# A change to a kernel

A Trainium2 kernel in raw Bass. Each change is traced through the code before it is run; then its result is given, and at the end why.

## The inputs

The reference program's inputs, by name, type and shape:

~~~text
L0_attn_x: float32 [4, 1024, 128]
L0_attn_in_proj_w: float32 [2, 512, 128]
L0_attn_conv_w: float32 [2, 256, 4]
L0_attn_conv_b: float32 [2, 256]
L0_attn_x_proj_w: float32 [2, 40, 256]
L0_attn_dt_proj_w: float32 [2, 256, 8]
L0_attn_dt_proj_b: float32 [2, 256]
L0_attn_A_log: float32 [2, 256, 16]
L0_attn_D: float32 [2, 256]
L0_attn_out_proj_w: float32 [2, 128, 256]
L0_ffn_Wq: float32 [16, 128, 64]
L0_ffn_Wk: float32 [16, 128, 64]
L0_ffn_Wv: float32 [16, 8, 128, 64]
L0_ffn_Wo: float32 [16, 8, 64, 128]
L0_ffn_Wsel_v: float32 [16, 8, 128]
L0_ffn_Wsel_o: float32 [16, 8, 128]
L0_ffn_ln1_g: float32 [128]
L0_ffn_ln1_b: float32 [128]
L0_ffn_ln2_g: float32 [128]
L0_ffn_ln2_b: float32 [128]
L0_ffn_W1: float32 [128, 512]
L0_ffn_b1: float32 [512]
L0_ffn_W2: float32 [512, 128]
L0_ffn_b2: float32 [128]
L1_attn_Wqkv: float32 [384, 128]
L1_attn_Wo: float32 [128, 128]
L1_attn_log_xi: float32 [16]
L1_attn_pi_gate_logit: float32 [16]
L1_attn_e_gate_logit: float32 [16]
L1_ffn_ln1_g: float32 [128]
L1_ffn_ln1_b: float32 [128]
L1_ffn_ln2_g: float32 [128]
L1_ffn_ln2_b: float32 [128]
L1_ffn_wq: float32 [128, 128]
L1_ffn_bq: float32 [128]
L1_ffn_wk: float32 [128, 128]
L1_ffn_bk: float32 [128]
L1_ffn_wv: float32 [128, 128]
L1_ffn_bv: float32 [128]
L1_ffn_wo: float32 [128, 128]
L1_ffn_bo: float32 [128]
L1_ffn_gate_w: float32 [128, 8]
L1_ffn_gate_b: float32 [8]
L1_ffn_w1: float32 [8, 128, 512]
L1_ffn_b1: float32 [8, 512]
L1_ffn_w2: float32 [8, 512, 128]
L1_ffn_b2: float32 [8, 128]
~~~

## The kernel

This version passes the check below. Parts that the changes do not touch are left out, as marked.

~~~python
import numpy as np
import concourse.bass as bass
from concourse import mybir
from contextlib import ExitStack
F32 = mybir.dt.float32
BF16 = mybir.dt.bfloat16
U32, I32 = mybir.dt.uint32, mybir.dt.int32
ALU = mybir.AluOpType
ACT = mybir.ActivationFunctionType
AX = mybir.AxisListType
NB = 4
L = 1024
# ... lines 13 to 25 left out
class Ring:
    def __init__(self, nc, ctx, name, slots, steps, place=None):
# ... lines 28 to 31 left out
        self.turn, held = {}, [0] * len(slots)
# ... lines 33 to 35 left out
    def ap(self, step):
        return self.slots[self.q[step]]
    def empty(self, e, step):
        if self.turn[step] > 1:
            e.wait_ge(self.read[self.q[step]], self.turn[step] - 1)
    def filled(self, e, step):
        e.wait_ge(self.full[self.q[step]], self.turn[step])
    def taken(self, e, step):
        e.wait_ge(self.read[self.q[step]], self.turn[step])
    def fill(self, step):
        return self.full[self.q[step]], 1
    def take(self, step):
        return self.read[self.q[step]], 1
class Pairs:
# ... lines 50 to 52 left out
        self.q, self.place, self.before, self.reader, self.turn = {}, {}, {}, {}, {}
        at, count, seen = 0, {"v": 0, "s": 0}, [{"v": 0, "s": 0} for _ in range(n)]
        banks = PS[:, 0:512 * n].rearrange("p (b n) -> p b n", b=n)
        for k, (step, apart, reader) in enumerate(uses):
# ... lines 57 to 72 left out
    def half(self, step, h):
        return self.q[step][0][:, h, :] if len(self.q[step]) == 1 else self.q[step][h][:, 0, :]
    def ap(self, step):
        return self.q[step]
    def empty(self, e, step):
        for reader, count in self.before[step].items():
            if count:
                e.wait_ge(self.read[reader], count)
    def filled(self, e, step):
        e.wait_ge(self.full, self.place[step])
    def taken(self, e, step):
        e.wait_ge(self.read[self.reader[step]], self.turn[step])
    def fill(self, step):
        return self.full, 1
    def take(self, step):
        return self.read[self.reader[step]], 1
# ... lines 89 to 108 left out
        self.ps = ctx.enter_context(nc.psum_tensor("ps", [128, 4096], F32))
        self.ident = sb("ident", [128, 128])
# ... lines 111 to 114 left out
        self.X = sb("X", [128, NB * NT, D])
# ... lines 116 to 140 left out
class Mamba:
    NS = 16
    LAG = 2
    NCS = 5
    def __init__(self, nc, ctx, room, c, W):
# ... lines 146 to 173 left out
        self.steps, place = self.order()
# ... lines 175 to 177 left out
        PS = c.ps
# ... lines 179 to 232 left out
    def order(self):
        out, place, N, units = [], {}, len(self.items), 2 * self.NS
# ... lines 235 to 255 left out
        for step, slot in self.first():
# ... lines 257 to 283 left out
        for step in (("gate", N - 1, 1), ("post", N - 1), ("post_t", N - 1)):
# ... lines 285 to 306 left out
        S = self.rs[:, :, at]
# ... lines 308 to 338 left out
        for step in self.steps:
# ... lines 340 to 363 left out
    def tensor(self, pe):
# ... lines 365 to 367 left out
        for step in self.steps:
# ... lines 369 to 442 left out
            elif kind == "post":
                l, Z = self.items[n][1], self.ZS[n % 2]
# ... lines 445 to 456 left out
    def scalar(self, s):
# ... lines 458 to 460 left out
        s.activation(c.identb[:, :], c.ident[:, :], ACT.Copy).then_inc(c.identb_done, 1)
        for step in self.steps:
# ... lines 463 to 471 left out
            elif kind == "setup":
                s.wait_ge(self.sel_in, 16)
                s.activation(self.sel[:, :, :], self.T[:, 0:self.NS].unsqueeze(2).to_broadcast([128, self.NS, 128]),
                             ACT.Copy).then_inc(self.sel_done, 1)
                s.wait_ge(self.weights_in, 16 * 7)
                for l in range(2):
                    for h in range(2):
                        s.activation(self.dd[:, l, h, :], c.ident[:, :], ACT.Copy, scale=self.w_d[:, l, h:h + 1]).then_inc(self.dd_done, 1)
                s.activation(self.w_a[:, :, :, :], self.w_a[:, :, :, :], ACT.Exp).then_inc(self.a_done, 1)
                s.wait_ge(self.a_done, 1)
                s.activation(self.w_a[:, :, :, :], self.w_a[:, :, :, :], ACT.Copy, scale=-1.0).then_inc(self.a_done, 1)
                s.wait_ge(self.a_done, 2)
            elif kind == "rows_t":
# ... lines 485 to 487 left out
                s.activation(self.xt(self.items[n][0])[:, 3:L + 3], r.ap(fill), ACT.Copy).then_inc(*r.take(fill))
            elif kind == "in_t":
# ... lines 490 to 496 left out
                if h < 2:
                    s.activation(self.XC[n % 2][:, h, :], ps, ACT.Identity,
                                 bias=self.w_cb[:, l, h:h + 1]).then_inc(*r.take(fill))
                else:
                    s.activation(self.ZS[n % 2][:, h - 2, :], ps, ACT.Copy).then_inc(*r.take(fill))
# ... lines 502 to 507 left out
            elif kind == "bc_t":
# ... lines 509 to 518 left out
                s.activation(self.BC[n % 2][:, :], ps, ACT.Copy).then_inc(self.bc_hi, 1)
            elif kind == "bc_mid":
                r.taken(s, ("bc", n))
                s.activation(self.BC[n % 2][32:64, :], self.T[32:64, :], ACT.Copy)
                s.activation(self.BC[n % 2][64:128, :], self.T[64:128, :], ACT.Copy).then_inc(self.bc_mid, 1)
            elif kind == "bc_lo":
                s.wait_ge(self.bc_res, n + 1)
                s.activation(self.BC[n % 2][64:128, :], self.T[64:128, :], ACT.Copy).then_inc(self.bc_ready, 1)
            elif kind == "dt_t":
# ... lines 528 to 533 left out
                s.activation(self.R[h][:, :], ps, ACT.Relu, bias=self.w_db[:, l, h:h + 1]).then_inc(*r.take(fill))
# ... lines 535 to 540 left out
            elif kind == "soft_t":
                h, fill = step[2], ("soft", n, step[2])
                r.filled(s, fill)
                if n > 0:
                    kept, in_psum, _ = self.last_units(n - 1, h)
                    s.wait_ge(self.exp_done, self.exps[kept])
                    r.filled(s, self.slot(in_psum))
                s.wait_ge(self.u_done, 2 * n + h + 1)
                s.activation(self.DT[:, h, :], r.ap(fill), ACT.Copy).then_inc(*r.take(fill))
            elif kind == "exp":
# ... lines 551 to 557 left out
                else:
                    if n >= 4:
                        r.taken(s, self.slot(n - 4))
                    s.activation(self.DA[n % 4][:, :], self.DT[:, h, :], ACT.Exp,
                                 scale=scale).then_inc(self.exp_done, 1)
            elif kind == "post_t" and self.items[n][1] == 0:
                fill = "post", n
                r.filled(s, fill)
                s.activation(self.xt(self.items[n][0])[:, 3:L + 3], r.ap(fill), ACT.Copy).then_inc(*r.take(fill))
        c.own_count_a = own.n
    def vector(self, v):
        c, r = self.c, self.r
        own = Own(v, c.own_v)
        for step in self.steps:
# ... lines 572 to 586 left out
            elif kind == "bc_t":
# ... lines 588 to 593 left out
                v.tensor_tensor(self.T, r.ap(fill), self.BC[n % 2][:, :], ALU.subtract).then_inc(*r.take(fill))
# ... lines 595 to 612 left out
            elif kind == "scan":
                HH, place = self.HH[n % 4][:, :], r.ap(self.slot(n))
# ... lines 615 to 618 left out
                else:
                    v.wait_ge(self.mult_done, self.n("mult", n))
                    v.wait_ge(self.exp_done, self.exps[n])
# ... lines 622 to 624 left out
                ins.then_inc(*r.take(self.slot(n)))
            elif kind == "gate":
                h, Z = step[2], self.ZS[n % 2]
                v.wait_ge(self.silu_done, 2 * (n + 1))
                v.wait_ge(self.sum_done, 2 * self.NS * n + self.NS * (h + 1))
                v.tensor_tensor(Z[:, h, :], self.PY, Z[:, h, :], ALU.mult).then_inc(self.gated, 1)
            elif kind == "post_t" and self.items[n][1] == 1:
                Xb, fill = flat(c.batch(self.items[n][0])), ("post", n)
                r.filled(v, fill)
                v.tensor_tensor(Xb, Xb, r.ap(fill), ALU.add).then_inc(*r.take(fill))
# ... lines 635 to 644 left out
        for step in self.steps:
# ... lines 646 to 673 left out
    S = lambda i: c.rs[:, i, at]
# ... lines 675 to 705 left out
class SwitchHead:
# ... lines 707 to 709 left out
    def __init__(self, nc, ctx, room, c, W):
        self.c, self.W = c, W
        keep = lambda name, shape, dt=F32: ctx.enter_context(nc.sbuf_tensor(name, shape, dt))
# ... lines 713 to 718 left out
        c.pieces = nc.dram_tensor("n_pieces", (2, 2, 96, L), BF16, kind="Internal").ap()
# ... lines 720 to 733 left out
        self.OR = [sb(f"OR{u}", [128, 2, 512]) for u in range(2)]
# ... lines 735 to 738 left out
        self.MX, self.MB = sb("MX", [128, 2, 32]), sb("MB", [128, 2, 8])
        self.MR = sb("MR", [128, 2, 32])
# ... lines 741 to 754 left out
        self.WF1, self.WF2 = WF[:, 0:512], WF[:, 512:1024].rearrange("p (f n) -> p f n", f=4)
        self.f = flat(self.XN[:, :, :])
        self.GTF = WF[:, 0:L]
        tile = lambda u: flat(c.Y[:, u * NT:(u + 1) * NT, :])
        self.Y0, self.Y1, self.RT = tile(0), tile(1), self.TG[:, 0:2, :].rearrange("p a n -> p (a n)")
        self.CSN = tile(2), tile(3)
# ... lines 761 to 768 stand in the diff
        norms = [s for s in self.steps if s[0] in ("norm", "f_ln1", "f_ln2", "d_norm")]
# ... lines 770 to 776 stand in the diff
        self.og_in = [ctx.enter_context(nc.semaphore(f"s_og_in{u}")) for u in range(self.NG)]
    def order(self):
        out = []
        self.out = out
        out.extend([("weights_q", 0, 0), ("weights_v", 0, 0)])
        rows, vs = self.rows(), chain(*(self.v(k) for k in range(1, 8 * NB)))
        for _ in self.norm_pieces("norm", 0):
            pass
        out.extend([("consts", 0), ("rows", 0), ("gate", 0, 0)])
        self.qk(0, 0)
        out.extend([("swap", 0, 0, 0), ("rope", 0, 0, 0), ("top_a", 0, 0, 0), ("top_b", 0, 0, 0)])
        self.qk(0, 1)
        out.extend([("swap", 0, 0, 1), ("rope", 0, 0, 1), ("top_c", 0, 0, 0), ("top_d", 0, 0, 0), ("gv_store", 0), ("gates_of", 0, 0),
                    ("gates_first", 0)])
        next(rows)
        out.append(("max", *self.of_tile(0)))
        for t, _ in enumerate(self.v(0)):
            if t == 1:
                out.append(("join", *self.of_tile(0)))
            elif t == 2:
                out.append(("most", *self.of_tile(0)))
            elif t == 3:
                next(rows)
                out.extend(("exp", *self.of_tile(0), h) for h in range(2))
                out.append(("max", *self.of_tile(1)))
# ... lines 802 to 808 stand in the diff
        for m in range(2, 64 * NB + self.GATED + 2):
            b = m // 64
            if b < NB and m % 64 == (0 if b else 2):
                ahead = chain(self.prelude(b + 1) if b + 1 < NB else self.tables(), self.ffn(b - 1) if b > 0 else iter(()),
                              self.decay() if b + 1 == NB else iter(()))
            if m % 64 == 56:
                for _ in ahead:
                    pass
            self.turn(m, rows, vs, first if m < 10 else ahead)
# ... lines 818 to 823 left out
    def turn(self, m, rows, vs, ahead):
        out, (b, j), d, N = self.out, self.pair(m // 8), m % 8, 64 * NB
        part = lambda late: ((m - late) // 4, (m - late) % 4)
        due = lambda late: 0 <= m - late < N
        tile = lambda late: self.of_tile(m - late)
        if b < NB:
            if d == 0:
                if m // 8 + 1 < 8 * NB:
                    out.append(("gates_of", *self.pair(m // 8 + 1)))
            if d == 3 and m > 8:
# ... lines 834 to 839 stand in the diff
            out.append(("over", *half(6)))
        if k == 1 and due(5):
            out.append(("gather", *half(5)))
        if d in (3, 5) and b < NB and m // 8 + 1 < 8 * NB:
            out.append(("swap", *self.pair(m // 8 + 1), d // 2 - 1))
        if m < 7:
            next(ahead)
        if due(self.GATED):
            h, e = part(self.GATED)
            out.append(("gated", *self.of_half(h), e))
        if due(self.GATED + 1):
            h, e = part(self.GATED + 1)
            out.append(("onto", *self.of_half(h), e))
        if due(0):
# ... lines 854 to 867 stand in the diff
            out.append(("scale", *half(6)))
        if due(self.GATED + 1) and part(self.GATED + 1)[1] == 3:
            out.append(("collect", *self.of_half(part(self.GATED + 1)[0])))
# ... lines 871 to 880 stand in the diff
            next(ahead, None)
        if d in (2, 4):
            self.qk(m // 8 + 1, d // 2 - 1)
        if m < 4:
            next(ahead)
        if due(self.GATED - 2):
            h, e = part(self.GATED - 2)
            out.append(("gate_in", *self.of_half(h), e))
# ... lines 889 to 894 left out
    def gate_pieces(self, b, r):
        self.out.append(("gate_t", b, r))
        yield
    def gates_first(self):
        out = self.out
        out.append(("gate", 0, 1))
# ... lines 901 to 907 left out
        out.extend([("gate_store", 0), ("out_weights", 0, 0)])
        yield
    def prelude(self, b):
# ... lines 911 to 914 left out
        for r in range(2):
            out.append(("gate", b, r))
# ... lines 917 to 922 left out
        out.extend([("gate_store", b), ("gv_store", b)])
        yield
    def qk(self, k, side):
# ... lines 926 to 942 left out
    def of_tile(self, g):
        return *self.pair(g // 8), g % 8
    def tables(self):
        for step in (("load",), ("em",), ("slope", 0), ("slope", 1), ("angle",), ("turns", 0), ("rest", 0), ("clamp", 0),
                     ("turns", 1), ("rest", 1), ("clamp", 1), ("sine",), ("sign",), ("stripe", 0), ("stripe", 1)):
# ... lines 948 to 1002 left out
    def tile(self, b, j, t):
        return 64 * b + 8 * j + t
# ... lines 1005 to 1008 left out
    def sync(self, sp):
# ... lines 1010 to 1015 left out
        for step in self.steps:
# ... lines 1017 to 1039 left out
            elif kind == "sums":
                k = self.half(*step[1:])
                sp.wait_ge(self.exp_done, 8 * (k + 1))
# ... lines 1043 to 1057 left out
            elif kind == "over":
# ... lines 1059 to 1062 left out
                if k > 1:
                    sp.wait_ge(self.ot_done, k - 1)
# ... lines 1065 to 1068 left out
            elif kind == "gv_store":
                if b > 1:
                    sp.wait_ge(self.gvj_in, 16 * (8 * (b - 1) - 1))
# ... lines 1072 to 1074 left out
            elif kind == "weights_q":
# ... lines 1076 to 1078 left out
                sp.dma_start(self.WQ[:, :, :], W["s_qk"][:, :, step[2], :]).then_inc(self.wq_in, 16)
            elif kind == "weights_v":
# ... lines 1081 to 1083 left out
                sp.dma_start(self.WV[:, :], W["s_v"][:, 1024 * j:1024 * (j + 1)]).then_inc(self.wv_in, 16)
            elif kind == "gates_of":
                j = step[2]
                k = self.turns(b, j)
                if k:
# ... lines 1089 to 1091 left out
                    sp.dma_start(self.GVJ[j % 2][:, :, :].rearrange("p t e -> p (t e)"),
                                 self.gv_d[b % 2, :, j, :]).then_inc(self.gvj_in, 16)
            elif kind == "swap":
                k = n("qk", *step[1:])
                sp.wait_ge(self.raw_done, k)
                if k > 1:
                    sp.wait_ge(self.rope_done, k - 1)
# ... lines 1099 to 1140 left out
            elif kind == "d_load":
                sp.wait_ge(self.values_done, 64 * NB)
# ... lines 1143 to 1158 left out
    def half(self, b, j, q):
        return 2 * self.turns(b, j) + q
    def of_half(self, h):
        return h // 16, h // 2 % 8, h % 2
    def tops(self, b):
        return 1 + 4 * b
    def tensor(self, pe):
        c, r, n = self.c, self.r, self.n
        for step in self.steps:
# ... lines 1168 to 1189 left out
            elif kind == "gate_t":
# ... lines 1191 to 1194 left out
                r.empty(pe, step)
                for t in range(4):
                    at = 512 * j + 128 * t if b == 0 else 256 * t + 128
                    ins = pe.transpose(ps[:, t * 128:(t + 1) * 128], self.f[:, at:at + 128], c.ident[:, :])
                ins.then_inc(*r.fill(step))
            elif kind == "qk":
                pe.wait_ge(self.wq_in, 16 * (self.turns(b, j) + 1))
                r.taken(pe, ("rows", b))
                r.empty(pe, step)
# ... lines 1204 to 1206 left out
            elif kind == "v":
                t = step[3]
                pe.wait_ge(self.wv_in, 16 * (self.turns(b, j) + 1))
                r.empty(pe, step)
# ... lines 1211 to 1214 left out
            elif kind == "row" and step[4] == 0:
                t, QF, two = step[3], self.QF[self.turns(b, j) % 2], (step, (*step[:4], 1))
                pe.wait_ge(self.rope_done, 2 * (self.turns(b, j) + 1))
                for x in two:
                    r.empty(pe, x)
                for a in range(4):
                    for x in range(4):
                        for h in range(2):
                            hs, at = slice(64 * h, 64 * h + 64), 128 * t + 32 * a
                            keys = QF[hs, 1, :].rearrange("p (k x n) -> p k x n", x=4, n=32)[:, :, x, :]
                            place = r.ap(two[h])[32 * x:32 * x + 32, 256 * a:256 * a + 256]
                            ins = pe.matmul(place.rearrange("p (k n) -> p k n", n=32), QF[hs, 0, at:at + 32], keys,
                                            start=True, stop=True)
                            if a == x == 3:
                                ins.then_inc(*r.fill(two[h]))
            elif kind == "join":
# ... lines 1231 to 1255 stand in the diff
            elif kind == "onto":
                q, e = step[3:]
                pe.wait_ge(self.wo_in, 16 * (self.turns(b, j) + 1))
                x = 4 * self.half(b, j, q) + e
                pe.wait_ge(self.og_done, x + 1)
                if e == 0:
                    pe.wait_ge(self.outt_done, self.half(b, j, q))
                for i in range(2):
                    ins = pe.matmul(self.Z, self.WO[j % 2][:, 2 * e + i, :], self.OG[x % self.NG][:, i, :],
                                    start=e == i == 0, stop=e == 3 and i == 1)
                ins.then_inc(self.onto_done, 1)
            elif kind == "f_t":
                at = self.part(step)
                pe.wait_ge(self.outt_done, 16 * (b + 1) - (at.stop < NT))
                r.empty(pe, step)
                for t in range(at.stop - at.start):
                    x = (at.start + t) * 128
                    ins = pe.transpose(ps[:, t * 128:(t + 1) * 128], self.OUTT[b % 2][:, x:x + 128], c.ident[:, :])
                ins.then_inc(*r.fill(step))
            elif kind == "f_rows":
                pe.wait_ge(self.aff_done, 2 * b + 1 + (b == NB - 1 and j > 1))
                r.empty(pe, step)
                for t in range(2):
                    ins = pe.transpose(ps[:, t * 128:(t + 1) * 128], self.XN[:, 2 * j + t, :], c.ident[:, :])
                ins.then_inc(*r.fill(step))
            elif kind == "f_up":
                pe.wait_ge(self.wf_in, 32 * (b + 1))
                r.taken(pe, ("f_rows", b, j))
                r.empty(pe, step)
# ... lines 1285 to 1288 left out
            elif kind == "f_down":
                r.taken(pe, ("f_up", b, j))
                r.empty(pe, step)
# ... lines 1292 to 1296 left out
            elif kind == "d_rows":
                pe.wait_ge(self.ln_out, self.ln(("d_norm", 0)))
                r.empty(pe, step)
# ... lines 1300 to 1316 left out
    def scalar(self, s):
        c, r, n = self.c, self.r, self.n
        for step in self.steps:
# ... lines 1320 to 1324 left out
            elif kind in ("norm_out", "f_ln1_out", "f_ln2_out", "d_norm_out"):
# ... lines 1326 to 1329 left out
                if kind == "norm_out" and b > 0:
                    r.filled(s, ("gate_t", b - 1, 1))
# ... lines 1332 to 1340 left out
            elif kind == "rows":
                r.filled(s, step)
                s.activation(self.xt(b), ps, ACT.Copy).then_inc(*r.take(step))
            elif kind == "gate":
# ... lines 1345 to 1348 left out
                elif j == 1:
                    r.filled(s, ("gate_t", b, 0))
                s.activation(self.f, ps, ACT.Sigmoid).then_inc(*r.take(step))
            elif kind == "gate_t":
# ... lines 1353 to 1355 left out
                s.activation(self.GTF[:, 512 * j:512 * j + 512], ps[:, 0:512], ACT.Copy).then_inc(*r.take(step))
            elif kind == "qk":
# ... lines 1358 to 1360 left out
                    s.wait_ge(self.swap_in, 64 * (k - 1))
                s.activation(self.YV, ps, ACT.Copy, scale=1.0 if step[3] else 0.125).then_inc(self.raw_done, 1)
            elif kind == "row":
                x = self.head(step)
                r.filled(s, step)
                if x >= self.NP:
# ... lines 1367 to 1381 stand in the diff
                    P, at = self.P[x % self.NP][:, 256 * a:256 * a + 256], 8 * (g % 4) + 4 * h + a
                    ins = s.activation(P, P, ACT.Exp, bias=self.MB[:, g % 2, 4 * h + a:4 * h + a + 1],
# ... lines 1384 to 1394 stand in the diff
            elif kind == "f_up":
                r.filled(s, step)
                if b < NB - 1 and j > 0:
                    r.filled(s, ("f_down", b, j - 1))
                elif j > 1:
                    r.filled(s, ("f_down", b, j - 2))
# ... lines 1401 to 1403 left out
                ins.then_inc(*r.take(step))
            elif kind == "t_em":
                s.wait_ge(self.t_in, 16 * 6)
                dr = self.dr
                s.activation(c.EM[:, :, :], self.Y0[:, 0:768].rearrange("p (a b) -> p a b", a=6), ACT.Copy)
# ... lines 1409 to 1415 left out
            elif kind == "d_rows":
                r.filled(s, step)
                r.filled(s, ("v", 2, 7, 7))
                s.activation(self.xt(0), ps, ACT.Copy).then_inc(*r.take(step))
            elif kind == "d_hi":
# ... lines 1421 to 1425 left out
                s.activation(self.GT[:, 0, :], self.RT, ACT.Copy).then_inc(self.d_hi, 1)
            elif kind == "d_mid":
                s.wait_ge(self.d_res, 2 * j + 1)
                s.activation(self.GT[:, 1, :], self.Y0, ACT.Copy).then_inc(self.d_mid, 1)
            elif kind == "d_lo":
# ... lines 1431 to 1433 left out
                s.activation(self.GT[:, 2, :], self.Y0, ACT.Copy).then_inc(self.d_lo, 1)
    def vector(self, v):
# ... lines 1436 to 1439 left out
        for step in self.steps:
# ... lines 1441 to 1461 left out
            elif kind in ("top_a", "top_b", "top_c", "top_d") and self.narrow(b, j):
# ... lines 1463 to 1469 left out
                v.tensor_reduce(self.M1[:, :], groups(src), AX.X, ALU.max).then_inc(*own.up())
                own.wait()
                v.tensor_tensor(groups(dst), groups(src), bcast(self.M1[:, :], 8), ALU.is_equal).then_inc(self.top_v, 1)
            elif kind in ("top_a", "top_b", "top_c", "top_d"):
# ... lines 1474 to 1480 left out
                if kind in ("top_a", "top_c"):
                    own.wait()
                    v.tensor_reduce(M1, groups(src), AX.X, ALU.max).then_inc(*own.up())
# ... lines 1484 to 1487 left out
                else:
                    own.wait()
                    v.tensor_reduce(M1, groups(T), AX.X, ALU.max).then_inc(*own.up())
# ... lines 1491 to 1508 left out
            elif kind == "qk":
                k = n(*step)
                v.wait_ge(self.raw_done, k)
                if k > 1:
                    v.wait_ge(self.rope_done, k - 1)
                v.scalar_tensor_tensor(self.TA[:, 0, :], ps, 1.0 if step[3] else 0.125, self.CS[:, 0, :],
                                       ALU.mult, ALU.mult).then_inc(*r.take(step))
            elif kind == "v":
                t, u, k = step[3], j % 2, self.turns(b, j)
                r.filled(v, step)
                if t == 0:
                    v.wait_ge(self.gvj_in, 16 * k)
                    if k > 1:
                        v.wait_ge(self.values_done, 8 * (k - 1))
                if n(*step) > 1:
                    v.wait_ge(self.v_done, n(*step) - 1)
                gate = self.GVJ[u][:, t, :].rearrange("p (h e) -> p h e", h=2).unsqueeze(2).to_broadcast([128, 2, 64, 8])
                four = lambda x: x.rearrange("p (h q e) -> p h q e", h=2, e=8)
                v.tensor_tensor(four(self.VP), four(ps), gate, ALU.mult).then_inc(*r.take(step))
            elif kind == "max":
                g = self.tile(*step[1:])
                v.wait_ge(self.mx_zero, 2)
                if g > 1:
                    v.wait_ge(self.flipped, g - 1)
                for h in range(2):
                    x = self.head((*step, h))
                    r.taken(v, ("row", *step[1:], h))
                    ins = v.tensor_reduce(self.MX[:, g % 2, 4 * h:4 * h + 4],
                                          self.P[x % self.NP][:, :].rearrange("p (a k) -> p a k", a=4), AX.X, ALU.max)
                ins.then_inc(self.mx_done, 1)
            elif kind == "join":
# ... lines 1540 to 1547 stand in the diff
                v.wait_ge(self.exp_done, x + 1)
                if g == 0:
                    v.wait_ge(self.top_done, 1)
                elif g > 1:
                    v.wait_ge(self.values_done, g - 1)
                v.transpose(self.PT[g % 2][:, step[4], :], self.P[x % self.NP][:, :]).then_inc(self.pt_done, 1)
            elif kind == "recip":
                k = self.half(*step[1:])
                v.wait_ge(self.su_in, 16 * (k + 1))
                v.tensor_reduce(self.SR[:, 0, :], self.SG[:, :, :].rearrange("p x e -> p e x"), AX.X, ALU.add).then_inc(self.recip_done, 1)
# ... lines 1558 to 1563 left out
            elif kind == "collect":
# ... lines 1565 to 1567 left out
                if j == 0:
                    if b > 1:
                        r.filled(v, ("f_t", b - 2))
                    v.tensor_copy(half, self.Z).then_inc(self.outt_done, 1)
                else:
                    v.wait_ge(self.outt_done, k - 1)
                    v.tensor_tensor(half, half, self.Z, ALU.add).then_inc(self.outt_done, 1)
            elif kind == "f_t":
# ... lines 1576 to 1578 left out
                v.tensor_tensor(half, half, ps[:, 0:half.shape[1]], ALU.add).then_inc(*r.take(step))
            elif kind == "f_down":
                y = flat(self.XN[:, 2 * j:2 * j + 2, :])
                r.filled(v, step)
                v.tensor_tensor(y, y, ps[:, 0:256], ALU.add).then_inc(*r.take(step))
            elif kind in ("t_slope", "t_angle", "t_turns", "t_rest", "t_clamp", "t_sign", "t_stripe"):
                self.table(v, own, kind, j)
            elif kind == "d_qk":
# ... lines 1587 to 1592 left out
                v.tensor_tensor(self.RT, ps, self.CSN[0], ALU.mult).then_inc(*r.take(step))
            elif kind == "d_qk2":
# ... lines 1595 to 1598 left out
                v.tensor_tensor(self.Y0, ps, self.CSN[1], ALU.mult).then_inc(*r.take(step))
            elif kind == "d_v":
                r.filled(v, step)
                v.wait_ge(c.pieces_out, 64)
                v.tensor_copy(self.Y1, ps).then_inc(*r.take(step))
# ... lines 1604 to 1671 left out
    def affine(self, e, own, kind, b, *p):
        at = self.part((kind, b, *p))
        X, row = self.XN[:, at, :], lambda i: self.lnp[:, i, :].unsqueeze(1).to_broadcast([128, at.stop - at.start, 128])
        if kind == "f_b2":
            for q in (at.stop // 2 - 2, at.stop // 2 - 1):
                self.r.taken(e, ("f_down", b, q))
            e.tensor_tensor(X, X, row(4), ALU.add).then_inc(self.b2_done, 1)
# ... lines 1679 to 1681 left out
        e.tensor_tensor(X, X, row(g), ALU.mult).then_inc(*own.up())
        own.wait()
        e.tensor_tensor(X, X, row(g + 1), ALU.add).then_inc(*((self.aff_done, 1) if kind == "f_aff" else own.up()))
        if kind == "f_end":
            own.wait()
            rows = self.c.batch(b)[:, at, :]
            e.tensor_tensor(rows, rows, X, ALU.add).then_inc(self.aff_done, 1)
# ... lines 1689 to 1721 left out
    def gpsimd(self, g):
        n = self.n
        self.own_p = own = Own(g, self.c.own_g)
        g.memset(self.MX[:, :, :], 0.0).then_inc(self.mx_zero, 1)
        g.memset(self.MR[:, :, :], 0.0).then_inc(self.mx_zero, 1)
# ... lines 1727 to 1729 left out
        for step in self.steps:
# ... lines 1731 to 1734 left out
            elif step[0] == "rope":
                qk = ("qk", *step[1:])
                k = n(*qk)
# ... lines 1738 to 1740 left out
                self.r.taken(g, qk)
                p = self.turns(step[1], step[2])
                if p > 1:
                    for h in range(2):
                        self.r.filled(g, ("row", *self.pair(p - 2), 7, h))
                g.tensor_tensor(self.QF[p % 2][:, step[3], :], self.TA[:, 0, :], self.TA[:, 1, :],
                                ALU.add).then_inc(self.rope_done, 1)
            elif step[0] == "gated":
# ... lines 1749 to 1752 left out
                g.wait_ge(self.ot_done, k + 1)
                g.tensor_tensor(OG, OG, self.OT[k % 2][:, :].unsqueeze(1).to_broadcast([128, 2, 512]), ALU.mult).then_inc(self.og_done, 1)
            elif step[0] == "d_qk2":
                self.r.taken(g, ("d_qk", *step[1:]))
                self.r.taken(g, step)
# ... lines 1758 to 1766 left out
            elif step[0] == "v":
                t, V = step[3], self.V[step[2] % 2]
                VP = self.VP.rearrange("p (h q e) -> p h q e", h=2, e=8)
                self.r.taken(g, step)
                if t == 0 and self.turns(*step[1:3]) > 1:
                    g.wait_ge(self.values_done, 8 * (self.turns(*step[1:3]) - 1))
                g.tensor_tensor(VP[:, :, :, 0:4], VP[:, :, :, 0:4], VP[:, :, :, 4:8], ALU.add).then_inc(*own.up())
                own.wait()
                g.tensor_tensor(VP[:, :, :, 0:2], VP[:, :, :, 0:2], VP[:, :, :, 2:4], ALU.add).then_inc(*own.up())
                own.wait()
                g.tensor_tensor(V[:, :, t, :], VP[:, :, :, 0], VP[:, :, :, 1], ALU.add).then_inc(self.v_done, 1)
# ... lines 1778 to 1784 stand in the diff
                                ALU.mult).then_inc(self.ot_done, 1)
class NarrowAttentions:
    S, N = 2 * NB, 4 * NB
    LEAD = 12
    def __init__(self, nc, ctx, room, c, W):
        self.c, self.W = c, W
# ... lines 1791 to 1798 left out
        self.half = sb("half", [128, NT])
        self.OC, self.RS = sb("OC", [128, 512]), sb("RS", [128, 16])
        self.MX, self.MM = sb("MX", [128, 2, 2, 4, 8]), sb("MM", [128, 64])
        self.MT, self.M3, self.MR = sb("MT", [32, 128]), sb("M3", [32, 3, 128], BF16), sb("MR", [32, 128])
# ... lines 1803 to 1816 left out
        engine = {"rows": "s", "qk2": "v", "v": "v", "row": "v", "max_t": "s", "col": "s", "finish": "v",
                  "out_t": "s", "out": "v"}
        who = lambda s: ("v" if s[1] < NB else "s") if s[0] == "qk" else engine[s[0]]
        self.r = Pairs(nc, ctx, "n_psum", c.ps, 7, [(s, s[0] in ("row", "col"), who(s)) for s in self.steps if s[0] in engine or s[0] == "qk"])
        self.last_col = {s[1]: s for s in self.steps if s[0] == "col"}
        self.last_row = {(s[1], s[2] // 2): s for s in self.steps if s[0] == "row"}
# ... lines 1823 to 1827 left out
        for name in ("consts_in", "zero_g", "va0_done", "half_done", "ln_chain", "ln_out", "gain_done", "own_gain", "f_done",
                     "lo_done", "res_done", "mx_done", "mm_done", "m_in", "m_s",
# ... lines 1830 to 1863 left out
        for step in ((kind + "_sums", s, 0), (kind + "_sums", s, 1), (kind, s)):
# ... lines 1865 to 1874 left out
        pieces, before = ("max_t", "max_parts"), None
# ... lines 1876 to 1888 left out
    def order(self):
# ... lines 1890 to 1900 left out
        for n in range(self.N):
# ... lines 1902 to 1907 left out
            for i, step in enumerate(cols):
# ... lines 1909 to 1913 left out
                if i % half == 0:
                    k, rows = 2 * n + i // half, 0
                    due = count[k + 1] - (self.LEAD if k + 1 < 2 * self.N else 0) + (self.LEAD if k + 2 < 2 * self.N else 0)
                first, place = True, self.has_values(n, i, step)
# ... lines 1918 to 1942 left out
    def spread(self, side, gone, pieces, i, steps):
# ... lines 1944 to 1966 left out
    def sync(self, sp):
        W, r = self.W, self.r
        for step in self.steps:
# ... lines 1970 to 1986 left out
            elif kind == "max_parts":
                h = step[2]
                sp.wait_ge(self.m_s, 2 * n + h + 1)
                for i in range(3):
                    for hh in range(2):
                        row = 64 * hh + self.base(n) + i
# ... lines 1993 to 1996 left out
    def tensor(self, pe):
        c, r = self.c, self.r
        for step in self.steps:
# ... lines 2000 to 2027 left out
            elif kind == "max_t":
# ... lines 2029 to 2031 left out
                pe.transpose(ps[0:32, 0:128], self.MM[:, 32 * h:32 * h + 32], c.ident[:, :]).then_inc(*r.fill(step))
# ... lines 2033 to 2055 left out
    def row(self, pe, step, ps):
# ... lines 2057 to 2087 left out
    def values(self, pe, step):
# ... lines 2089 to 2110 left out
        ins.then_inc(self.values_done, 1)
    def scalar(self, s):
        c, r, n_ = self.c, self.r, self.n
        scale = float(np.float32(1.0) / np.sqrt(np.float32(8.0)))
        for step in self.steps:
            kind, n = step[0], step[1]
            ps = r.ap(step) if step in r.q else None
            if kind == "rows":
# ... lines 2119 to 2121 left out
                s.activation(self.XT, ps, ACT.Copy).then_inc(*r.take(step))
            elif kind == "qk" and n >= NB:
# ... lines 2124 to 2126 left out
                s.activation(self.F, ps, ACT.Identity, bias=self.bqk[:, step[2]:step[2] + 1]).then_inc(*r.take(step))
            elif kind == "max_t":
# ... lines 2129 to 2132 left out
                s.activation(self.MT[:, :], ps[0:32, 0:128], ACT.Copy, scale=-1.0).then_inc(*r.take(step))
            elif kind == "col":
# ... lines 2135 to 2138 left out
                if k >= 3:
                    s.wait_ge(self.values_done, k - 2)
# ... lines 2141 to 2144 left out
                ins.then_inc(*r.take(step))
            elif kind == "copy":
                k = n_(*step)
                s.wait_ge(self.values_done, 8 * k)
                if k > 1:
                    r.filled(s, ("finish", (k - 2) // 4, (k - 2) % 4))
                s.activation(self.OC[:, :], self.OB, ACT.Copy).then_inc(self.oc_done, 1)
            elif kind == "out_t":
# ... lines 2153 to 2155 left out
                s.activation(self.OT, ps, ACT.Copy).then_inc(*r.take(step))
    def vector(self, v):
# ... lines 2158 to 2160 left out
        v.memset(self.MX[:, 1, :, :, :], -3e38).then_inc(self.mx_done, 1)
        v.wait_ge(self.mx_done, 1)
        for step in self.steps:
# ... lines 2164 to 2183 left out
            elif kind == "qk" and n < NB:
# ... lines 2185 to 2188 left out
                v.tensor_tensor(self.F, ps, self.CSN[:, 0, :], ALU.mult).then_inc(*r.take(step))
            elif kind == "qk2":
# ... lines 2191 to 2194 left out
                v.tensor_tensor(self.R, ps, self.CSN[:, 1, :], ALU.mult).then_inc(*r.take(step))
            elif kind == "v":
# ... lines 2197 to 2200 left out
                if n > 2:
                    v.wait_ge(self.values_done, 64 * (n - 2))
# ... lines 2203 to 2210 left out
                ins.then_inc(*r.take(step))
            elif kind == "row":
# ... lines 2213 to 2222 left out
                ins.then_inc(*r.take(step))
# ... lines 2224 to 2231 left out
            elif kind == "finish":
# ... lines 2233 to 2246 left out
                ins.then_inc(*r.take(step))
            elif kind == "out":
                dst = c.batch(n) if n < NB else c.Y[:, (n - NB) * NT:(n - NB + 1) * NT, :]
                r.filled(v, step)
                v.tensor_tensor(flat(dst), flat(dst), ps, ALU.add).then_inc(*r.take(step))
# ... lines 2252 to 2255 left out
        c, S = self.c, lambda i: self.c.rs[:, i, :]
# ... lines 2257 to 2310 left out
    def gpsimd(self, g):
        c, r = self.c, self.r
        own = Own(g, self.own_gain)
        row = lambda t, i: t[:, i, :].unsqueeze(1).to_broadcast([128, NT, 128])
# ... lines 2315 to 2320 left out
        for step in self.steps:
# ... lines 2322 to 2326 left out
            elif kind == "gain":
# ... lines 2328 to 2330 left out
                g.tensor_tensor(XN, XN, row(t, 0), ALU.mult).then_inc(*own.up())
                own.wait()
                g.tensor_tensor(XN, XN, row(t, 1), ALU.add).then_inc(self.gain_done, 1)
            elif kind == "out" and n >= NB:
                dst = c.Y[:, (n - NB) * NT:(n - NB + 1) * NT, :]
                r.taken(g, step)
                g.tensor_tensor(dst, dst, row(self.lnp, 3), ALU.add).then_inc(self.y_done, 1)
# ... lines 2338 to 2341 left out
            elif kind == "max_parts":
                m, M3, MT, MR = 2 * n + step[2], self.M3, self.MT[:, :], self.MR[:, :]
# ... lines 2344 to 2348 left out
                g.tensor_tensor(MR, MT, M3[:, 0, :], ALU.subtract).then_inc(*own.up())
                own.wait()
                g.tensor_copy(M3[:, 1, :], MR).then_inc(*own.up())
                own.wait()
                g.tensor_tensor(MR, MR, M3[:, 1, :], ALU.subtract).then_inc(*own.up())
                own.wait()
                g.tensor_copy(M3[:, 2, :], MR).then_inc(self.m_s, 1)
            elif kind in ("hi", "mid", "lo"):
                self.split(g, own, step)
class Experts:
    WIDE, ROW = 256, 257
    TILES = (NB * L + 8 * (WIDE - 1)) // WIDE
    NW, NS = 4, 4
    def __init__(self, nc, ctx, room, c, W):
# ... lines 2363 to 2365 left out
        self.tri, self.ones, self.keep = sb("tri", [128, 128]), sb("ones", [128, 128]), sb("keep", [128, 8 * T])
# ... lines 2367 to 2381 left out
        PS = c.ps
        self.pair = [PS[:, 0:1024], PS[:, 1024:2048]]
        self.gates, self.rank, self.count = PS[:, 2048:2048 + 8 * T], PS[:, 2560:2560 + 8 * T], PS[:, 3072:3072 + 8 * T]
        self.flip = [PS[:, 2048:2048 + self.WIDE], PS[:, 2560:2560 + self.WIDE]]
# ... lines 2386 to 2460 left out
    def turn(self, pe, k):
# ... lines 2462 to 2568 left out
    def choose(self, v, own):
# ... lines 2570 to 2575 left out
        v.tensor_reduce(M1, LG, AX.X, ALU.max).then_inc(*own.up())
# ... lines 2577 to 2581 left out
        v.tensor_reduce(M1, T1, AX.X, ALU.max).then_inc(*own.up())
        own.wait()
        v.tensor_tensor(self.OH[:, :, :], T1, bcast(M1, 8), ALU.is_equal).then_inc(self.hot, 1)
    def place(self, v, own):
# ... lines 2586 to 2590 left out
        v.tensor_tensor_scan(flat2(INC), self.keep[:, :], self.count, 0.0, ALU.mult, ALU.add).then_inc(*own.up())
# ... lines 2592 to 2609 left out
        v.tensor_reduce(self.PF[:, :], POS.rearrange("p e t -> p t e"), AX.X, ALU.add).then_inc(*own.up())
# ... lines 2611 to 2615 left out
        v.tensor_reduce(self.TF[:, :], self.TE[:, :, :], AX.X, ALU.add).then_inc(*own.up())
# ... lines 2617 to 2640 left out
def program(nc, W, out):
    with ExitStack() as ctx:
# ... lines 2643 to 2650 left out
        def _(sp):
            sp.dma_start(c.ident[:, :], W["c_ident"]).then_inc(c.ident_in, 16)
# ... lines 2653 to 2680 left out
    half = lambda v: np.moveaxis(v.reshape(2, 2, 128, *v.shape[2:]), 2, 0)
# ... lines 2682 to 2704 left out
    half = 16
# ... lines 2706 to 2726 left out
    rows = np.zeros((128, 3), np.float32)
# ... lines 2728 to 2780 left out
~~~

## The check

Each version is built for the chip and then run in the instruction-level simulator with its race detector on. The run must end, and the outputs must be finite and agree with the reference within bounds. A version can fail by a data race, a semaphore race, a deadlock, NaN or inf, wrong values, a read of memory that it has not written, or a refusal by the build. The simulator fills memory that was never written with NaN and refuses most reads of bytes that still belong to an earlier tile.

## Change 1, to the kernel above

~~~diff
--- before.py
+++ after.py
@@ -761,8 +761,9 @@
         self.steps = self.order()
         self.n = Tally(self.steps)
         PS = c.ps
-        self.O, self.Z = PS[:, 3072:3584], PS[:, 3584:4096]
-        ring = ("rows", "gate", "gate_t", "qk", "v", "row", "join", "f_t", "f_rows",
+        self.O, self.Z = [PS[:, 3072 + 128 * u:3200 + 128 * u] for u in range(2)], PS[:, 3584:4096]
+        self.flip, self.spread = PS[0:32, 3328:3456], PS[:, 3456:3464]
+        ring = ("rows", "gate", "gate_t", "qk", "v", "row", "f_t", "f_rows",
                 "f_up", "f_down", "d_rows", "d_qk", "d_qk2", "d_v")
         self.r = Ring(nc, ctx, "s_psum", [PS[:, u * 1024:(u + 1) * 1024] for u in range(3)],
                       [s for s in self.steps if s[0] in ring])
@@ -770,7 +771,7 @@
         self.norm = {s: self.NORMS + i + 1 for i, s in enumerate(norms)}
         c.norm_count = self.NORMS + len(norms)
         for name in ("consts_in", "zeroed", "ln_chain", "ln_out", "top_v", "own_top", "b2_done", "spill_out", "top_done", "gates_out", "gv_out", "raw_done", "swap_in", "turn_done",
-                     "rope_done", "wq_in", "wv_in", "gvj_in", "v_done", "mx_zero", "mx_done", "flipped", "most_done", "exp_done",
+                     "rope_done", "wq_in", "wv_in", "gvj_in", "v_done", "mx_zero", "mx_done", "flipped", "most_done", "bias_full", "bias_read", "exp_done",
                      "pt_done", "values_done", "o_done", "su_out", "su_in", "recip_done", "sums_out", "or_in", "ot_done", "og_done", "wo_in", "onto_done", "outt_done", "wf_in", "xn_in", "aff_done",
                      "t_in", "t_s", "t_v", "ij_in", "d_f", "d_hi", "d_mid", "d_lo", "d_res"):
             self.__setattr__(name, ctx.enter_context(nc.semaphore("s_" + name)))
@@ -802,7 +803,7 @@
             elif t == 5:
                 out.extend([("join", *self.of_tile(1)), ("turn", *self.of_tile(0), 0)])
             elif t == 6:
-                out.extend([("most", *self.of_tile(1)), ("turn", *self.of_tile(0), 1)])
+                out.append(("turn", *self.of_tile(0), 1))
         out.append(("gates_of", *self.pair(1)))
         first = self.gates_first()
         last = self.last_ffn()
@@ -834,6 +835,8 @@
                 out.append(("out_weights", b, j))
             next(rows)
         k, half = m % 4, lambda late: self.of_half((m - late) // 4)
+        if due(1):
+            out.insert(len(out) - due(0), ("most", *tile(1)))
         if k == 1 and due(5):
             out.append(("sums", *half(5)))
         if k == 2 and due(6):
@@ -854,14 +857,12 @@
             out.append(("max", *tile(0)))
         for _ in range(2 if m == 2 else 1):
             next(vs, None)
-        if due(0):
-            out.append(("join", *tile(0)))
         if due(1):
             out.extend([("exp", *tile(1), 0), ("exp", *tile(1), 1)])
         if k == 1 and due(5):
             out.append(("recip", *half(5)))
         if due(1):
-            out.extend([("turn", *tile(1), 0), ("turn", *tile(1), 1)])
+            out.append(("turn", *tile(1), 0))
         if k == 1 and due(5):
             out.append(("spread", *half(5)))
         if k == 2 and due(6):
@@ -871,10 +872,11 @@
         if due(2):
             g = m - 2
             out.append(("values", *self.pair(g // 8), g % 8))
-            if g % 4 == 3:
-                out.append(("keep", *self.of_half(g // 4)))
+            out.append(("keep", *tile(2)))
         if due(0):
-            out.append(("most", *tile(0)))
+            out.append(("join", *tile(0)))
+        if due(1):
+            out.append(("turn", *tile(1), 1))
         if d in (3, 5) and b < NB and m // 8 + 1 < 8 * NB:
             out.append(("rope", *self.pair(m // 8 + 1), d // 2 - 1))
         if m < N:
@@ -1231,25 +1233,26 @@
                 g = self.tile(*step[1:])
                 pe.wait_ge(self.mx_zero, 2)
                 pe.wait_ge(self.mx_done, g + 1)
-                r.empty(pe, step)
-                pe.transpose(ps[0:32, 0:128], self.MX[:, g % 2, :], c.ident[:, :]).then_inc(self.flipped, 1)
+                pe.transpose(self.flip, self.MX[:, g % 2, :], c.ident[:, :]).then_inc(self.flipped, 1)
             elif kind == "most":
-                g, join = self.tile(*step[1:]), ("join", *step[1:])
+                g = self.tile(*step[1:])
                 pe.wait_ge(self.most_done, g + 1)
+                if g > 0:
+                    pe.wait_ge(self.bias_read, g)
                 for x in range(4):
-                    ins = pe.matmul(r.ap(join)[32 * x:32 * x + 32, 512:520], self.MR[:, g % 2, :], c.ident[:, 0:8],
+                    ins = pe.matmul(self.spread[32 * x:32 * x + 32, :], self.MR[:, g % 2, :], c.ident[:, 0:8],
                                     start=True, stop=True)
-                ins.then_inc(*r.fill(join))
+                ins.then_inc(self.bias_full, 1)
             elif kind == "values":
                 t, g = step[3], self.tile(*step[1:])
                 pe.wait_ge(self.pt_done, 2 * (g + 1))
                 if t == 0:
                     pe.wait_ge(self.v_done, 8 * (self.turns(b, j) + 1))
-                if g % 4 == 0:
-                    pe.wait_ge(self.o_done, g // 4)
+                if g > 1:
+                    pe.wait_ge(self.o_done, g - 1)
                 for i in range(NT):
                     for h in range(2):
-                        place = self.O[64 * h:64 * h + 64, 128 * (g % 4):128 * (g % 4) + 128].rearrange("p (a n) -> p a n", n=32)
+                        place = self.O[g % 2][64 * h:64 * h + 64, :].rearrange("p (a n) -> p a n", n=32)
                         P = self.PT[g % 2][:, h, :].rearrange("p (a k n) -> p a k n", a=4, n=32)[:, :, i, :]
                         ins = pe.matmul(place, self.V[j % 2][:, h, i, :], P, start=i == 0, stop=i == NT - 1)
                 ins.then_inc(self.values_done, 1)
@@ -1367,15 +1370,15 @@
                     s.wait_ge(self.pt_done, x - self.NP + 1)
                 s.activation(self.P[x % self.NP][:, :], ps, ACT.Copy).then_inc(*r.take(step))
             elif kind == "most":
-                g, join = self.tile(*step[1:]), ("join", *step[1:])
-                r.filled(s, join)
+                g = self.tile(*step[1:])
+                s.wait_ge(self.bias_full, g + 1)
                 if g > 1:
                     s.wait_ge(self.exp_done, 2 * (g - 1))
-                s.activation(self.MB[:, g % 2, :], r.ap(join)[:, 512:520], ACT.Copy).then_inc(*r.take(join))
+                s.activation(self.MB[:, g % 2, :], self.spread, ACT.Copy).then_inc(self.bias_read, 1)
             elif kind == "exp":
                 g, x, h = self.tile(*step[1:4]), self.head(step), step[4]
                 if h == 0:
-                    r.taken(s, ("join", *step[1:4]))
+                    s.wait_ge(self.bias_read, g + 1)
                     if g % 4 == 0 and g >= 8:
                         s.wait_ge(self.su_out, 16 * (g // 4 - 1))
                 for a in range(4):
@@ -1384,11 +1387,12 @@
                                        accum_out=self.SU[:, g // 4 % 2, at:at + 1])
                 ins.then_inc(self.exp_done, 1)
             elif kind == "keep":
-                k = self.half(*step[1:])
-                s.wait_ge(self.values_done, 4 * (k + 1))
-                if k > 1:
-                    s.wait_ge(self.ot_done, k - 1)
-                s.activation(self.OR[k % 2][:, 0, :], self.O, ACT.Copy).then_inc(self.o_done, 1)
+                g = self.tile(*step[1:])
+                s.wait_ge(self.values_done, g + 1)
+                if g >= 8:
+                    s.wait_ge(self.ot_done, g // 4 - 1)
+                s.activation(self.OR[g // 4 % 2][:, 0, 128 * (g % 4):128 * (g % 4) + 128], self.O[g % 2],
+                             ACT.Copy).then_inc(self.o_done, 1)
             elif kind == "f_rows":
                 r.filled(s, step)
                 s.activation(self.TT[:, j % 2 * 256:(j % 2 + 1) * 256], ps[:, 0:256], ACT.Copy).then_inc(*r.take(step))
@@ -1540,8 +1544,8 @@
                 g = self.tile(*step[1:])
                 v.wait_ge(self.flipped, g + 1)
                 if g > 1:
-                    r.filled(v, ("join", *self.of_tile(g - 2)))
-                v.tensor_reduce(self.MR[0:8, g % 2, :], ps[0:8, 0:128].rearrange("p (x n) -> p n x", x=4), AX.X, ALU.max,
+                    v.wait_ge(self.bias_full, g - 1)
+                v.tensor_reduce(self.MR[0:8, g % 2, :], self.flip[0:8, :].rearrange("p (x n) -> p n x", x=4), AX.X, ALU.max,
                                 negate=True).then_inc(self.most_done, 1)
             elif kind == "turn":
                 g, x = self.tile(*step[1:4]), self.head(step)
@@ -1778,7 +1782,7 @@
             elif step[0] == "scale":
                 k = self.half(*step[1:])
                 g.wait_ge(self.or_in, 32 * (k + 1))
-                g.wait_ge(self.o_done, k + 1)
+                g.wait_ge(self.o_done, 4 * (k + 1))
                 if k > 1:
                     g.wait_ge(self.og_done, 4 * (k - 1))
                 g.tensor_tensor(self.OT[k % 2][:, :], self.OR[k % 2][:, 0, :], self.OR[k % 2][:, 1, :],
~~~

### Trace

1. The diff, in its order.
- `self.O` becomes two views, columns 3072:3200 and 3200:3328. `self.flip` is rows 0:32 of columns 3328:3456, and `self.spread` is columns 3456:3464. "join" leaves the ring.
- Semaphores `bias_full` and `bias_read` are added.
- Prologue: `most` of tile 1 is dropped, so it comes from the loop at m=2.
- `turn()`: `most(m-1)` is inserted near the front, `keep` runs every tile, and `join(m)` and `turn(m-1, 1)` move behind `values`.
- Tensor: join writes `flip`, most writes `spread`, values writes `O[g % 2]` behind `o_done` g-1.
- Scalar: most reads `spread`, exp waits on `bias_read`, keep reads `O[g % 2]` into a 128-column slice of OR.
- Vector: join reads `flip`, waiting `bias_full` g-1.
- GpSimd: scale waits `o_done` 4(k+1).

2. Banks. A bank holds 512 fp32 columns. Columns 3072 to 3583 are bank 6, so `O[0]`, `O[1]`, `flip` and `spread` all lie in bank 6. `Z` is bank 7 and the ring holds banks 0 to 5. Before the change, `flip` sat in columns 0:128 of a 1024-wide slot and the bias in 512:520, which are two banks, and bank 6 held only O. The Trainium skill's PSUM page says two engines may not touch one bank and quadrant at once, reads included, whatever the columns. Every pair of engines on bank 6 therefore needs an order.

3. Emission in iteration m: `most(m-1)`, `max(m)`, `exp(m-1,0)`, `exp(m-1,1)`, `turn(m-1,0)`, `values(m-2)`, `keep(m-2)`, `join(m)`, `turn(m-1,1)`. For bank 6, TensorE runs most(m-1), values(m-2), join(m), then most(m), values(m-1). ScalarE runs most(m-1), exp(m-1), keep(m-2), then most(m). VectorE reads `flip` in its join(m-1), between TensorE's join(m-1) and TensorE's most(m-1).

4. Is VectorE's read of `flip` apart from TensorE's writes? After join(m) the next printed bank 6 write on TensorE is most(m), which has `pe.wait_ge(self.most_done, g + 1)` with g=m. The reduction must end first. For tile 0, join at t=1 and most at t=2 keep the same order, and join(1) at t=5 follows it. That pair is closed.

5. Is VectorE's read of `flip` apart from ScalarE's reads? VectorE join(1) waits for `flipped` 2, and at m=2 ScalarE most(1) waits for `bias_full` 2, which follows it. keep(m-2) against VectorE join(m): the latter waits for `flipped` m+1 only. TensorE's join(m) does not wait for keep(m-2), so this pair depends on the next step.

6. Does join(m) wait for keep(m-2)? At m=2, TensorE finishes values(0), which raises `values_done` to 1. ScalarE keep(0) waits for exactly that, `s.wait_ge(self.values_done, g + 1)`, and reads `O[0]` on all four quadrants. TensorE's join(2) waits for `mx_zero` 2 and `mx_done` 3. max(2) needs its two row heads taken by ScalarE and `flipped` 1; neither involves keep(0), whose `o_done` join does not read. So the transpose into `flip`, bank 6 quadrant 0, and the ScalarE read of bank 6 quadrant 0 are unordered. This happens again for every m.

7. Could the order come through another chain? For keep(0) to precede join(2), max(2) would need rows that ScalarE copies after keep(0). max(2) precedes keep(0) in the list. Its row copies are emitted before it, since `turn()` calls `next(rows)` before it appends `max`, and the same step list drives every engine. So no such chain exists.

8. Middle trip, values against the two ScalarE reads, m=20. TensorE's values(18) waits for `pt_done` 38 and `o_done` 17. The first needs turn(18,1), hence exp(18,1), which ScalarE issues in iteration 19 before keep(17). The second is met by keep(16). TensorE's most(19) also waits for `bias_read` 19, which is ScalarE most(18), before keep(17) as well. So values(18) may write `O[0]` while keep(17) reads `O[1]`, or while ScalarE most(19), released by `bias_full` 20, reads `spread`. Both pairs are on bank 6. The two halves of O protect bytes but not the bank. The old wait on the keep before reuse is gone.

9. Accumulation. A `start=True` matmul in join, most or values clears bits across bank 6. TensorE issues all steps of one values group together, with h=0 in quadrants 0 and 1 and h=1 in quadrants 2 and 3, so no open group is hit. Sums stay right.

10. Deadlock. TensorE most(g) needs `bias_read` g, given by ScalarE most(g-1), one iteration earlier. values(g) needs keep(g-2), also earlier. turn(g) needs `values_done` g-1, from values(g-2), emitted one iteration before. The insert index `len(out) - due(0)` lands before the last entry, and line 836's `next(rows)` may end with row head 1. TensorE writes both heads at head 0, so its order holds. No cycle is visible. Lines 926 to 942, which hold `rows`, are not shown.

11. Counts at half boundaries. scale(half 0) comes at m=6 and waits for `o_done` 4; keep(3) is at m=5. keep(8) waits for `ot_done` 1, so OR[0] is free. The last tile, 255, is kept at m=257 within the loop. Slices 128*(g % 4) cover 0 to 511, and fp32 PSUM operands are legal for these engines. The MR reuse wait, `bias_full` g-1, means most(g-2) is done.

12. Weighing: bytes, counts and progress hold. The bank does not: TensorE writes bank 6 unordered with ScalarE's keep and most reads, first at join(2) against keep(0). No wait separates them on any schedule. The forecast is a PSUM bank conflict reported as a race.

Verdict before the run: it fails with a data race (chance of passing: 5 in 100).

### Result

The version failed with a data race.

~~~text
PsumBankConflict: PSUM bank conflict (core 0): Activation READ(ps) and the earlier PE WRITE(ps) both use PSUM bank 6, partitions 0-31, and nothing orders them: the earlier instruction is PE instruction #1467 and engine Activation is only synchronized with PE instructions through #1466.
Prior Instruction I-36412 :  PE Matmult wait:S[s_mx_done]>=3 out=[dt.float32@ps_set+3328:[[4096, 32], [1, 128]]] in=[dt.float32@ident_set:[[128, 128], [1, 128]], dt.float32@s_MX_set:[[64, 128], [1, 32]]] start_tensor_calc=True stop_tensor_calc=True is_transpose=True tile_size=(128, 32) tile_position=(0, 0)  update:S[s_flipped]++1
Current Instruction I-6600 : ACT Activation wait:S[s_values_done]>=1 out=[dt.float32@s_OR0_set:[[1024, 128], [1, 128]]] in=[dt.float32@ps_set+3072:[[4096, 128], [1, 128]], 0, 1, 0] func=ActivationFunctionType.Copy  update:S[s_o_done]++1
~~~

## Trying a fix

Steps 6 and 8 found this fault. PE instruction #1467 is join(2), writing `flip` at column 3328; the Activation is keep(0), reading `O[0]` at column 3072 behind `values_done` 1. A repair must order every TensorE write against both ScalarE reads of bank 6, including the prologue's join(1) after most(0) and the last values.

~~~diff
--- before.py
+++ after.py
@@ -1234,4 +1234,8 @@
                 pe.wait_ge(self.mx_zero, 2)
                 pe.wait_ge(self.mx_done, g + 1)
+                if g > 0:
+                    pe.wait_ge(self.bias_read, g)
+                if g > 1:
+                    pe.wait_ge(self.o_done, g - 1)
                 pe.transpose(self.flip, self.MX[:, g % 2, :], c.ident[:, :]).then_inc(self.flipped, 1)
             elif kind == "most":
@@ -1249,6 +1253,7 @@
                 if t == 0:
                     pe.wait_ge(self.v_done, 8 * (self.turns(b, j) + 1))
-                if g > 1:
-                    pe.wait_ge(self.o_done, g - 1)
+                pe.wait_ge(self.bias_read, min(g + 2, 64 * NB))
+                if g > 0:
+                    pe.wait_ge(self.o_done, g)
                 for i in range(NT):
                     for h in range(2):
~~~

Bank 6 becomes one chain per iteration: VectorE join(m-1), TensorE and ScalarE most(m-1), values(m-2), keep(m-2), TensorE join(m). Each new wait names a step earlier in the shared list, so no cycle should arise; `min(g + 2, 64 * NB)` keeps the last tile from waiting for a 257th read, and `o_done` g covers the last values, which no join precedes. The remaining risk is a left-out user of bank 6 or a phase boundary, now that join(0) touches the bank first. Chance of passing: 84 in 100.

The patched version passed the check.

The run confirms that the reported pair is ordered and no other fault shows; it was not run on a chip. The patch cures the fault. It gives up filling one `O` half while ScalarE reads the other. Each wait was not tested alone. In `join`, `bias_read` likely adds nothing: `mx_done` likely already implies ScalarE's `most` through the row copies (`rows` is left out). `o_done` g in `values` is needed only for tile 255.

## Why change 1 failed

The deciding rule is that two engines never touch one bank and quadrant at once, whatever the columns; it comes from the message and from the Trainium skill's PSUM page. Before the change bank 6 held only O, guarded by `values_done` and `o_done`, while `join` had its own ring slot. By that page a chip is harmed too if the accesses meet: `PSUM_COLLISION`, status 1004 and mostly wrong read data (not run).

The trace in hindsight. Step 6 decided it, and step 7 shuts the indirect chain.
- Step 5, "the latter waits for `flipped` m+1 only": for g > 1 VectorE's `join` also waits `bias_full` g-1. That does not order it with `keep`; in the patched version TensorE's `join` waiting on `o_done` does.
- Step 8, "The old wait on the keep before reuse is gone": it was replaced by `o_done` g-1, which still guards the same half but not the bank.
- Step 9, "clears bits across bank 6": `join` writes and clears quadrant 0 only, each matmul of `most` one quadrant, and each `start=True` matmul of `values` two.

Step 10's place for `rows` rests on left-out lines. The first result settles the `join` against `keep` pair. The `values` pairs of step 8 were not reported, so the run leaves them open; by the code the patched version orders both.

To carry over. When several PSUM regions are packed into one bank, check every engine's accesses there against those of every other engine by bank and quadrant, reads against reads included, since separate columns or double-buffered halves give no order.
